# A change to a kernel

A Trainium2 kernel in raw Bass. Each change is traced through the code before it is run; then its result is given, and at the end why.

## The inputs

The reference program's inputs, by name, type and shape:

~~~text
x: float32 [8, 256, 128]
ctx_1024: float32 [8, 256, 128]
g_xattn: float32 [2]
g_ffn: float32 [2]
L0_xattn_Wq: float32 [128, 128]
L0_xattn_bq: float32 [128]
L0_xattn_Wk: float32 [128, 128]
L0_xattn_bk: float32 [128]
L0_xattn_Wv: float32 [128, 128]
L0_xattn_bv: float32 [128]
L0_xattn_Wo: float32 [128, 128]
L0_xattn_bo: float32 [128]
L0_ffn_integration_weight: float32 [128]
L0_ffn_mu: float32 [128]
L0_ffn_router_w1: float32 [128, 32]
L0_ffn_router_b1: float32 [32]
L0_ffn_router_w2: float32 [32, 8]
L0_ffn_router_b2: float32 [8]
L0_ffn_halt_w1: float32 [128, 32]
L0_ffn_halt_b1: float32 [32]
L0_ffn_halt_w2: float32 [32, 1]
L0_ffn_halt_b2: float32 [1]
L0_ffn_expert_w1: float32 [8, 256, 64]
L0_ffn_expert_b1: float32 [8, 64]
L0_ffn_expert_w2: float32 [8, 64, 384]
L0_ffn_expert_b2: float32 [8, 384]
L0_ffn_shared_w1: float32 [256, 64]
L0_ffn_shared_b1: float32 [64]
L0_ffn_shared_w2: float32 [64, 384]
L0_ffn_shared_b2: float32 [384]
L0_ffn_shared_weight: float32 []
L0_ffn_refine_w1: float32 [128, 256]
L0_ffn_refine_b1: float32 [256]
L0_ffn_refine_w2: float32 [256, 128]
L0_ffn_refine_b2: float32 [128]
L1_ffn_Wr: float32 [128, 8]
L1_ffn_br: float32 [8]
L1_ffn_W1: float32 [8, 128, 512]
L1_ffn_b1: float32 [8, 512]
L1_ffn_W2: float32 [8, 128, 512]
L1_ffn_b2: float32 [8, 512]
L1_ffn_W3: float32 [8, 512, 128]
L1_ffn_b3: float32 [8, 128]
~~~

## The kernel

This version passes the check below. Parts that the changes do not touch are left out, as marked.

~~~python
import math
from contextlib import ExitStack
import concourse.bass as bass
from concourse import mybir
F32 = mybir.dt.float32
F32R = mybir.dt.float32r
BF16 = mybir.dt.bfloat16
U32 = mybir.dt.uint32
U16 = mybir.dt.uint16
I32 = mybir.dt.int32
F8 = mybir.dt.float8e4
ALU = mybir.AluOpType
ACT = mybir.ActivationFunctionType
AX = mybir.AxisListType
B, S, D = 8, 256, 128
T = B * S
P = 128
NT = T // P
CH = 512
NC = T // CH
TC = CH // P
BC = CH // S
H, HD = 16, 8
PAIRS = H // 2
# ... lines 25 to 30 left out
ROWS = 6 * HD
# ... lines 32 to 37 left out
ONE_BF16 = 0x3F80
# ... lines 39 to 45 left out
W_BUFS, X_BUFS = 4, 8
AHEAD = 3
L = NC - 1
GR = 2 * TC
# ... lines 50 to 52 left out
    def then(self, instruction):
        instruction.then_inc(self.semaphore, 1)
        self.n += 1
    def wait(self):
        self.engine.wait_ge(self.semaphore, self.n)
def flamingo(nc, a, out):
    ctx = ExitStack()
    with ctx:
        def sb(name, shape, dt=F32):
            return ctx.enter_context(nc.sbuf_tensor(name, shape, dt))
        def sem(name):
            return ctx.enter_context(nc.semaphore(name))
# ... lines 65 to 67 left out
        ident = sb("ident", [P, P])
# ... lines 69 to 73 left out
        gates = sb("gates", [P, 4])
        tg = sb("tg", [P, 4])
# ... lines 76 to 82 left out
        eb2 = sb("eb2", [P, 3 * D])
        choice_rows = sb("choice_rows", [P, 6])
# ... lines 85 to 100 left out
        choice_sel = sb("choice_sel", [P, 2, 4, P], BF16)
        weight_sel = sb("weight_sel", [P, 2, P], BF16)
        euler = sb("euler", [P, 8])
        stage_a = ctx.enter_context(ExitStack())
        def sa(name, shape, dt=F32):
            return stage_a.enter_context(nc.sbuf_tensor(name, shape, dt))
        ctxT = sa("ctxT", [P, T])
        wqT = sa("wqT", [P, D])
        wkT = sa("wkT", [P, D])
        wvT = sa("wvT", [P, D])
        wo = sa("wo", [P, 2, D])
# ... lines 112 to 122 stand in the diff
        negmax = sa("negmax", [P, PAIRS, 2, 2])
        max_parts = sa("max_parts", [P, 2, 2, 2, 2, 4], BF16)
        maxT = sa("maxT", [16, 2, S], BF16)
        sumsT = sa("sumsT", [P, CH // 32, 32])
        recip = sa("recip", [P, CH // 32, 2])
        recips = sa("recips", [P, CH])
        attnT = sa("attnT", [P, 2, 2, S])
# ... lines 130 to 133 left out
        hidden = sm("hidden", [P, 2, 4, NC, CH])
        hidden_end = nc.sbuf_base
        chosen = sm("chosen", [P, 2, 4, NC, CH], F8)
        shared_h = sm("shared_h", [96, NC, CH])
        soft = sm("soft", [P, 3, 2, CH])
        v = sm("v", [P, NC, CH])
        weight = sm("weight", [P, 2, NC, CH])
        sig_g = sm("sig_g", [P, 3, CH])
        sig_a = sm("sig_a", [P, 3, CH])
        halt = sm("halt", [P, CH])
        unmasked = sm("unmasked", [P, 2, CH])
        routeT = sm("routeT", [P, NC, CH], BF16)
        w1t = sm("w1t", [P, 3, CH])
        w2t = sm("w2t", [P, 2, CH])
        logits = sm("logits", [P, NT, E])
        top = sm("top", [P, NT, E])
        top_at = sm("top_at", [P, NT, E], U32)
        top_atf = sm("top_atf", [P, NT, 2])
# ... lines 152 to 158 stand in the diff
        def sc(name, shape, dt=F32):
            return stage_c.enter_context(nc.sbuf_tensor(name, shape, dt))
        ctxT2 = sc("ctxT2", [P, T])
        ctxm = sc("ctxm", [P, NT, D])
        b3 = sc("b3", [E, D])
# ... lines 164 to 172 left out
        before, ones = route_b[:, 0:P], route_b[:, P:2 * P]
# ... lines 174 to 176 left out
        probs2 = sc("probs2", [P, 2, 2, S])
        probsT = sc("probsT", [P, 2, 2, S])
        negmax2 = sc("negmax2", [P, B, 2])
        sums2 = sc("sums2", [P, B, 2])
# ... lines 181 to 203 left out
        shareT = sc("shareT", [E, NC, CH])
# ... lines 205 to 212 left out
        stacked = nc.dram_tensor("stacked", [2, D, 6, T], BF16).ap()
        sorted_x = nc.dram_tensor("sorted_x", [SLOTS, ROW], F32).ap()
        sorted_y = nc.dram_tensor("sorted_y", [2 * T + SLOTS, D], F32).ap()
        psum = ctx.enter_context(nc.psum_tensor("psum", [P, 8, CH], F32))
        bank = [psum[:, i, :] for i in range(8)]
# ... lines 218 to 221 left out
        for b in range(B):
            for h in range(H):
                slots.append(("head", b, h))
                if h in MAXIMA_AFTER and b + 1 < B:
                    slots.append(("max", b + 1, MAXIMA_AFTER.index(h)))
        slot_of = {what: n for n, what in enumerate(slots)}
# ... lines 228 to 233 stand in the diff
        bo_gated = sem("bo_gated")
        xb_ready = sem("xb_ready")
        xn_ready = sem("xn_ready")
        xT_psum = sem("xT_psum")
        xT_ready = sem("xT_ready")
        qkv_psum = sem("qkv_psum")
        qk_high = sem("qk_high")
        qk_used = sem("qk_used")
        v_ready = sem("v_ready")
        parts_ready = sem("parts_ready")
        stacked_out = [sem(f"stacked_out{c}") for c in range(NC)]
        stacks_in = [sem(f"stacks_in{c}") for c in range(NC)]
        key_ones = sem("key_ones")
# ... lines 247 to 250 left out
        max_rows_in = [sem(f"max_rows_in{half}") for half in range(2)]
        s2_ready = sem("s2_ready")
        exp_done = sem("exp_done")
        pv_done = sem("pv_done")
        attn_ready = sem("attn_ready")
        y_psum = sem("y_psum")
        x1_ready = sem("x1_ready")
        dve_step = sem("dve_step")
        pool_step = sem("pool_step")
        out_done = sem("out_done")
        weights_in = sem("weights_in")
        route_zero = sem("route_zero")
# ... lines 263 to 336 left out
        N_CONSTS = 9
# ... lines 338 to 340 left out
        def chunk(c):
            return slice(c * CH, (c + 1) * CH)
# ... lines 343 to 355 left out
        def last_read(name, c, i=0):
# ... lines 357 to 359 left out
            if n < 3:
                return ((exp_done, len(slots)), (x1_ready, B - 1), (x1_ready, B))[n]
# ... lines 362 to 370 left out
            return chosen_odd_ready, 4 * (d - 1) + j // 2 + 1
        def gate_use(it, c):
            return (4 + 3 * it) * c + 4 * NC * it
        @block.sync
# ... lines 375 to 385 stand in the diff
                sp.dma_start(dst[:], a[src]).then_inc(weights_in, 16)
            for dst, src in ((rb2, "rb2"), (hb2, "hb2"), (iw, "iw"), (fb2, "fb2")):
                sp.dma_start(dst[:], a[src].partition_broadcast(P)).then_inc(weights_in, 16)
# ... lines 389 to 411 stand in the diff
                    for r in range(2):
                        row = 64 * h + ROWS + r
                        sp.dma_start(qs[row:row + 1, 4 * half:4 * half + 4, b * S:(b + 1) * S],
                                     maxT[8 * h + 4 * r:8 * h + 4 * r + 4, half, :]).then_inc(max_rows_in[half], 16)
            stack_out(0)
# ... lines 417 to 422 stand in the diff
            place_maxima(1, 0)
            stack_in(2)
            place_maxima(1, 1)
            stack_out(3)
# ... lines 427 to 429 left out
            for b in range(3, B):
                place_maxima(b, 0)
                place_maxima(b, 1)
            sp.wait_ge(x1_ready, B)
            sp.dma_start(sorted_x.rearrange("(a b) f -> a (b f)", a=16 * (SLOTS // P)),
                         a["slots"].rearrange("(a b) f -> a (b f)", a=16 * (SLOTS // P))).then_inc(slots_cleared, 16)
            sp.wait_ge(gate_psum, gate_use(1, NC))
            sp.dma_start(ctxT2[:], a["ctxT"]).then_inc(ctx2_in, 16)
            cv = a["ctx"].rearrange("(t p) f -> p t f", p=P)
            for c in range(NC):
                sp.dma_start(ctxm[:, c * TC:(c + 1) * TC, :], cv[:, c * TC:(c + 1) * TC, :]).then_inc(ctx2_in, 16)
            for dst, src in ((wr[:], a["wr"]), (br[:], a["br"].partition_broadcast(P)), (b3[:], a["b3"]), (iota8[:], a["iota8"]),
                             (route_f[:], a["route_f"]), (route_b[:].bitcast(U16), a["route_b"]), (seen[:, 0, :].bitcast(U16), a["seen0"]),
                             (xp[:, :, :, D:D + 1].rearrange("p t k o -> p (t k) o").bitcast(U32), a["home"])):
                sp.dma_start(dst, src, allow_slow_non_contiguous=True).then_inc(small2_in, 16)
            sp.wait_ge(table_ready, 1)
            def load_weights(j):
                expert = sp.value_load(table[0:1, j, 0:1], min_val=0, max_val=E - 1)
                w = a["wall"][bass.ds(expert, 1)].rearrange("o p n -> (o p) n")
                if j >= W_BUFS:
                    sp.wait_ge(gated_ready, MT * (j - W_BUFS + 1))
                sp.dma_start(wb[:, j % W_BUFS, 0:W3_AT], w[:, 0:W3_AT]).then_inc(w_in[j % W_BUFS], 16)
                if j >= W_BUFS:
                    sp.wait_ge(down_psum, j - W_BUFS + 1)
                sp.dma_start(wb[:, j % W_BUFS, W3_AT:], w[:, W3_AT:]).then_inc(w3_in[j % W_BUFS], 16)
            def load_rows(j):
                start = sp.value_load(table[0:1, j, 1:2], min_val=0, max_val=SLOTS - P)
                if j >= X_BUFS:
                    sp.wait_ge(yb_out[j % X_BUFS], 16 * (j // X_BUFS))
                sp.dma_start(xb[:, j % X_BUFS, :], sorted_x[bass.ds(start, P), :]).then_inc(xb_in[j % X_BUFS], 16)
            load_weights(0)
            for c in range(NC):
                sp.wait_ge(rows_out[c], 16 * GR)
# ... lines 463 to 470 left out
            for i in range(X_BUFS):
                sp.wait_ge(yb_out[i], 16 * len(range(i, BLOCKS, X_BUFS)))
            ov = out.rearrange("(t p) f -> p t f", p=P)
            yv = sorted_y[0:2 * T, :].rearrange("(k t p) f -> k p t f", k=2, p=P)
            for c in range(NC):
                for k in range(2):
                    sp.dma_start(back[:, c * TC:(c + 1) * TC, k, :], yv[k, :, c * TC:(c + 1) * TC, :]).then_inc(back_in[c], 16)
            for c in range(NC):
                sp.wait_ge(added, c + 1)
                sp.dma_start(ov[:, c * TC:(c + 1) * TC, :], x[:, c * TC:(c + 1) * TC, :]).then_inc(out_done, 16)
            sp.wait_ge(out_done, 16 * NC)
        @block.gpsimd
        def _(pool):
# ... lines 484 to 499 left out
            steps.wait()
            slot_view = v_aug[:].rearrange("p b k (g a j) c -> p (b k g) a j c", a=2, j=4)
            for s in range(2):
                steps.then(nc.gpsimd.memset(slot_view[:, :, s, :, 16 * s + HD:16 * s + 2 * HD], 1.0))
# ... lines 504 to 517 stand in the diff
                steps.then(nc.gpsimd.tensor_tensor(shared_w[:, 1:2], euler[:, 4:5], shared_w[:, 0:1], ALU.pow))
                for i in range(3):
                    part = eb2_parts[:, 0, :]
                    steps.then(nc.gpsimd.tensor_copy(part, eb2[:]))
                    steps.wait()
                    for k in range(2):
                        rows = choice_rows[:, 3 * k + i:3 * k + i + 1]
                        if i == 0:
                            steps.then(nc.gpsimd.tensor_scalar(eb2_rows[:, k, :], part, rows, None, ALU.mult))
                        else:
                            steps.then(nc.gpsimd.tensor_scalar(eb2_parts[:, 1, :], part, rows, None, ALU.mult))
# ... lines 529 to 531 left out
                    if i < 2:
                        steps.then(nc.gpsimd.tensor_tensor(eb2[:], eb2[:], part, ALU.subtract))
# ... lines 534 to 538 left out
            for b in range(B):
# ... lines 540 to 543 left out
                for s in range(2):
                    dst = v_aug[:, b % BC].rearrange("p k (g a j) c -> p (k g) a j c", a=2, j=4)
                    src = v_all[:, 2 * b:2 * b + 2].rearrange("p t (g a j) d -> p (t g) a j d", a=2, j=4)
                    nc.gpsimd.tensor_copy(dst[:, :, s, :, 16 * s:16 * s + HD], src[:, :, s]).then_inc(v_aug_ready, 1)
                if b == 1:
                    add_output_bias()
                    scale_weights()
# ... lines 551 to 556 stand in the diff
                tc = slice(c * TC, (c + 1) * TC)
                nc.gpsimd.tensor_tensor(exp_gap[:, tc], euler[:, 0:TC], gap[:, tc], ALU.pow).then_inc(exp_gap_ready, 1)
            for c in range(NC):
                pool.wait_ge(chosen_ready, 8 + 4 * c)
                pool.wait_ge(chosen_odd_ready, 4 * c)
# ... lines 562 to 565 left out
            for c in range(NC):
# ... lines 567 to 570 left out
                steps.then(nc.gpsimd.tensor_tensor(xc, xc, fb2[:].rearrange("p (o f) -> p o f", o=1).to_broadcast([P, TC, D]), ALU.add))
# ... lines 572 to 598 left out
                home = xb[:, j % X_BUFS, D:D + 1].bitcast(U32)
                nc.gpsimd.indirect_dma_start(sorted_y, bass.IndirectOffsetOnAxis(ap=home, axis=0), yb[:, j % X_BUFS, :],
                                             None).then_inc(yb_out[j % X_BUFS], 16)
        @block.scalar
        def _(act):
# ... lines 604 to 621 stand in the diff
                nc.scalar.copy(xT[:, chunk(c)], bank[min(c, 2)][:]).then_inc(xT_ready, 1)
            for n, (what, b, h) in enumerate(slots):
                act.wait_ge(s2_ready, n + 1)
                if what == "max":
                    if b:
                        act.wait_ge(max_rows_in[h], 64 * b)
                    nc.scalar.copy(maxT[:, h, :], s2[n % 2].bitcast(BF16)[0:16, 0:S]).then_inc(exp_done, 1)
                else:
# ... lines 630 to 632 left out
                    nc.scalar.activation(probs[:, g % 2, h % 4, :, :], s2[n % 2].rearrange("p (k q) -> p k q", k=2), ACT.Exp,
                                         scale=float(HD) ** -0.5).then_inc(exp_done, 1)
                    if b == B - 1 and h in COPY_AFTER:
# ... lines 636 to 638 left out
            def first_gelu(c, j):
                m = 5 * c + j
                act.wait_ge(hidden_psum, m + 1)
                if j < 4:
                    nc.scalar.activation(hidden[:, 1, j, c, :], bank[m % 2][:], ACT.Gelu, bias=eb1[:, j:j + 1]).then_inc(gelu_done, 1)
                else:
                    nc.scalar.activation(shared_h[:, c, :], bank[m % 2][0:96, :], ACT.Gelu, bias=sb1[:, 0:1]).then_inc(gelu_done, 1)
            def router_gelu(rows, n):
                act.wait_ge(router_psum, n)
                nc.scalar.activation(router_h[rows, :], bank[3][rows, :], ACT.Gelu, bias=rb1[rows, 0:1]).then_inc(router_h_ready, 1)
            def copy_route(c):
                act.wait_ge(routeT_psum, c + 1)
                nc.scalar.copy(routeT[:, c, :], routing_bank("routeT", c).bitcast(BF16)[:, 0:CH]).then_inc(routeT_ready, 1)
# ... lines 652 to 654 left out
            def keep_weights(c):
                for k in range(2):
                    act.wait_ge(weight_psum, 2 * c + k + 1)
                    nc.scalar.copy(weight[:, k, c, :], routing_bank("weight", c, k)).then_inc(weight_ready, 1)
# ... lines 659 to 676 left out
            def gelus(c):
                n = NC + c
                for j in range(4):
# ... lines 680 to 683 left out
                    nc.scalar.activation(unmasked[:, e % 2, :], bank[(5 * n + j) % 2][:], ACT.Gelu, bias=eb1[:, j:j + 1]).then_inc(gelu_done, 1)
                act.wait_ge(hidden_psum, 5 * n + 5)
                nc.scalar.activation(shared_h[:, c, :], bank[(5 * n + 4) % 2][0:96, :], ACT.Gelu, bias=sb1[:, 0:1]).then_inc(gelu_done, 1)
            def softplus(it, c):
                for k in range(3):
# ... lines 689 to 693 left out
                    nc.scalar.activation(t, t, ACT.Ln, bias=1.0).then_inc(ln_done, 1)
            def sigmoids(it, c):
# ... lines 696 to 701 left out
                for i, (dst, bias) in enumerate(outs):
                    w = gate_use(it, c) + i
                    act.wait_ge(gate_psum, w + 1)
                    nc.scalar.activation(dst[:] if i == 0 else dst, bank[5 + w % 3][:], ACT.Sigmoid, bias=bias).then_inc(sigmoid_done, 1)
# ... lines 706 to 713 left out
            for c in range(NC):
                for m in range(2):
# ... lines 716 to 718 left out
                    nc.scalar.activation(w2t[:, m, :], bank[m][:], ACT.Gelu, bias=fb1[:, m:m + 1]).then_inc(refine_h_ready, 1)
            for c in range(NC):
                act.wait_ge(xT_psum, 2 * NC + c + 1)
                nc.scalar.copy(xT[:, chunk(c)], bank[4 + c][:]).then_inc(xT_ready, 1)
            def copy_xT3(c):
                act.wait_ge(xT_psum, 3 * NC + c + 1)
                nc.scalar.copy(xT[:, chunk(c)], bank[6][:]).then_inc(xT_ready, 1)
                tc = slice(c * TC, (c + 1) * TC)
                nc.scalar.copy(xp[:, tc, 1, 0:D], xp[:, tc, 0, 0:D]).then_inc(second_rows, 1)
# ... lines 728 to 731 left out
            for b in range(B + 1):
# ... lines 733 to 736 left out
                if b < B:
# ... lines 738 to 740 left out
                    for q in range(2):
                        last = nc.scalar.activation(probs2[:, b % 2, q, :], bank[b % 2][:, q * S:(q + 1) * S], ACT.Exp,
                                                    bias=negmax2[:, b, q:q + 1], accum_out=sums2[:, b, q:q + 1])
                    last.then_inc(exp2_done, 1)
                if b > 0:
# ... lines 746 to 748 left out
                    nc.scalar.copy(probsT[:, (b - 1) % 2, :, :].rearrange("p k q -> p (k q)"), bank[2 + (b - 1) % 2][:]).then_inc(probsT_ready, 1)
# ... lines 750 to 752 left out
            for c in range(NC):
                act.wait_ge(shareT_psum, c + 1)
                nc.scalar.copy(shareT[:, c, :], bank[4 + c % 2][0:E, :]).then_inc(shareT_ready, 1)
            def copy_rowsT(j):
# ... lines 757 to 759 left out
                nc.scalar.copy(xbT[:, j % 2, :], bank[6 + j % 2][:, 0:P]).then_inc(xbT_ready, 1)
            copy_rowsT(0)
            copy_rowsT(1)
            for j in range(BLOCKS):
# ... lines 764 to 766 left out
                for m in range(MT):
                    nc.scalar.activation(silu_g[:, j % 2, m, :], bank[j % 2][:, m * P:(m + 1) * P], ACT.Silu,
                                         bias=wb[:, j % W_BUFS, B1_AT + m:B1_AT + m + 1]).then_inc(silu_done, 1)
# ... lines 770 to 772 left out
        def _(dve):
# ... lines 774 to 781 left out
            def layer_norm_apply(c, n):
                dve.wait_ge(rstd_ready, n)
                for t in range(c * TC, (c + 1) * TC):
                    last = nc.vector.tensor_scalar(xn[:, t, :], x[:, t, :], meanvar[:, t, 0:1], rstd[:, t:t + 1],
                                                   ALU.subtract, ALU.mult)
                last.then_inc(xn_ready, 1)
            def layer_norm_rows(c):
                dve.wait_ge(rstd_ready, 3 * NC + c + 1)
                for t in range(c * TC, (c + 1) * TC):
                    last = nc.vector.tensor_scalar(xp[:, t, 0, 0:D], x[:, t, :], meanvar[:, t, 0:1], rstd[:, t:t + 1],
                                                   ALU.subtract, ALU.mult)
                last.then_inc(xn_ready, 1)
            for c in range(NC):
                dve.wait_ge(x_in[c], 16)
                layer_norm_stats(c)
                if c == 0:
                    layer_norm_apply(0, 1)
            for c in range(1, NC):
                layer_norm_apply(c, c + 1)
            dve.wait_ge(consts_in, 16 * N_CONSTS)
# ... lines 802 to 823 stand in the diff
                i = s1[n % 2][0]
                nc.vector.tensor_reduce(negmax[:, p].rearrange("p h q -> p (h q)"), psum[:, i:i + 2, :].rearrange("p h (q k) -> p (h q) k", q=2),
                                        AX.X, ALU.max, negate=True).then_inc(max_done, 1)
            def split_maxima(b, half):
                dve.wait_ge(max_done, PAIRS * b + 4 * half + 4)
                if b:
                    dve.wait_ge(s2_ready, slot_of["max", b - 1, half] + 1)
                high, low = (max_parts[:, half, :, :, r, :] for r in range(2))
                exact = negmax[:, 4 * half:4 * half + 4].rearrange("p c h q -> p q h c")
                steps.then(nc.vector.tensor_copy(high, exact))
                steps.wait()
                nc.vector.tensor_tensor(low, exact, high, ALU.subtract).then_inc(max_parts_ready, 1)
            def normalise(b):
                dve.wait_ge(pv_done, GROUPS * (b + 1))
                if b >= 2:
                    dve.wait_ge(y_psum, b - 1)
# ... lines 840 to 843 left out
                steps.then(nc.vector.reciprocal(recip[:], sumsT[:, :, HD::2 * HD]))
                steps.wait()
                steps.then(nc.vector.transpose(recips[:], recip[:].rearrange("p i (a o) -> p i a o", o=1).to_broadcast([P, CH // 32, 2, 16])))
                steps.wait()
                nc.vector.tensor_tensor(attnT[:, b % 2].rearrange("p h q -> p (h q)"), o[b % 2], recips[:], ALU.mult).then_inc(attn_ready, 1)
            def residual(b):
                dve.wait_ge(y_psum, b + 1)
# ... lines 851 to 853 left out
                nc.vector.scalar_tensor_tensor(xb, o[b % 2][:, 0:2 * D], tg[:, 0:1], xb, ALU.mult, ALU.add).then_inc(x1_ready, 1)
            def maxima_of(n):
                if n < B * PAIRS:
                    b, p = n // PAIRS, n % PAIRS
# ... lines 858 to 862 left out
            for b in range(B):
                for p in range(PAIRS):
# ... lines 865 to 868 left out
                    if b > 1 and b % BC == 1:
                        if p == 3:
                            dve.wait_ge(x1_ready, b - 1)
                            layer_norm_stats(b // BC - 1)
# ... lines 873 to 878 stand in the diff
                tc = slice(c * TC, (c + 1) * TC)
                dve.wait_ge(logits_psum, c + 1)
                nc.vector.tensor_tensor(logits[:, tc, :], routing_bank("logits", c)[:, 0:TC * E].rearrange("p (t e) -> p t e", e=E),
                                        rb2[:].rearrange("p (o e) -> p o e", o=1).to_broadcast([P, TC, E]), ALU.add).then_inc(logits_read, 1)
# ... lines 883 to 886 left out
                nc.vector.tensor_tensor(gap[:, tc], top[:, tc, 1], top[:, tc, 0], ALU.subtract).then_inc(gap_ready, 1)
# ... lines 888 to 892 left out
                for k in range(2):
                    steps.then(nc.vector.tensor_tensor(route[:, tc, 32 * k:32 * k + 24],
                                                       iota24[:].rearrange("p (o e) -> p o e", o=1).to_broadcast([P, TC, 24]),
                                                       top_atf[:, tc, k:k + 1].to_broadcast([P, TC, 24]), ALU.is_equal))
            def weigh_choices(c):
                tc = slice(c * TC, (c + 1) * TC)
# ... lines 899 to 908 left out
                for r in range(3):
                    part = route[:, tc, 64 + r:P:32]
# ... lines 911 to 918 left out
            dve.wait_ge(x1_ready, B)
# ... lines 920 to 922 left out
            dve.wait_ge(route_zero, 1)
# ... lines 924 to 937 left out
            def mask_first(it, c):
# ... lines 939 to 941 left out
                for j in range(4):
                    e = 4 * (NC * it + c) + j
                    dve.wait_ge(gelu_done, 5 * (NC * it + c) + j + 1)
                    src = unmasked[:, e % 2, :] if it else hidden[:, 1, j, c, :]
                    nc.vector.tensor_tensor(hidden[:, 0, j, c, :], src, chosen[:, 0, j, c, :], ALU.mult).then_inc(masked_first, 1)
# ... lines 947 to 1040 left out
            for c in range(NC):
# ... lines 1042 to 1046 left out
                nc.vector.scalar_tensor_tensor(xc, bank[2 + c % 2][:], tg[:, 2:3], xc, ALU.mult, ALU.add).then_inc(x2_ready, 1)
# ... lines 1048 to 1063 left out
            def choose(c):
# ... lines 1065 to 1067 left out
                nc.vector.tensor_tensor(lg, bank[7][:, c * TC * E:(c + 1) * TC * E].rearrange("p (t e) -> p t e", e=E),
                                        br[:].rearrange("p (o e) -> p o e", o=1).to_broadcast([P, TC, E]), ALU.add).then_inc(counts_read, 1)
# ... lines 1070 to 1074 left out
                nc.vector.tensor_tensor(gap2[:, tc], top2[:, tc, 1], top2[:, tc, 0], ALU.subtract).then_inc(gap2_ready, 1)
# ... lines 1076 to 1087 left out
            def weights_of(c):
# ... lines 1089 to 1096 left out
                nc.vector.scalar_tensor_tensor(second, gap2[:, tc], tg[:, 3:4], exps, ALU.mult, ALU.mult).then_inc(weighed, 1)
# ... lines 1098 to 1152 left out
            steps.then(nc.vector.tensor_tensor(shares[:], is_top[:], xp[:, :, :, D + 1:ROW].to_broadcast([P, NT, 2, E]),
# ... lines 1154 to 1178 left out
            for c in range(NC):
                dve.wait_ge(back_in[c], 32)
                tc = slice(c * TC, (c + 1) * TC)
                steps.then(nc.vector.tensor_tensor(x[:, tc, :], x[:, tc, :], back[:, tc, 0, :], ALU.add))
                steps.wait()
# ... lines 1184 to 1190 stand in the diff
                if c >= 2:
                    pe.wait_ge(qk_high, 4 * (c - 1))
                    pe.wait_ge(v_ready, c - 1)
                for t in range(TC):
                    last = nc.tensor.transpose(bk[0][:, t * P:(t + 1) * P], xn[:, c * TC + t, :], ident[:])
# ... lines 1196 to 1207 stand in the diff
                    pe.wait_ge(max_done, n - 1)
                for q in range(2):
                    for h in range(2):
                        last = nc.tensor.matmul(bank[s1[n % 2][h]][:, q * S:(q + 1) * S],
                                                qs[64 * h:64 * h + ROWS, p, b * S + q * P:b * S + (q + 1) * P],
                                                ks[64 * h:64 * h + ROWS, p, b * S:(b + 1) * S], start=True, stop=True)
                last.then_inc(s1_ready, 1)
            def transpose_maxima(b, half):
                n = slot_of["max", b, half]
                pe.wait_ge(max_parts_ready, 2 * b + half + 1)
                if n >= 2:
                    pe.wait_ge(exp_done, n - 1)
                for q in range(2):
                    last = nc.tensor.transpose(s2[n % 2].bitcast(BF16)[0:16, q * P:(q + 1) * P],
                                               max_parts[:, half, q].rearrange("p h r c -> p (h r c)"), identb[:])
                last.then_inc(s2_ready, 1)
            def scores_by_key(b, h):
# ... lines 1225 to 1229 left out
                rows = slice(64 * (h % 2), 64 * (h % 2) + ROWS + 2)
                for k in range(2):
                    last = nc.tensor.matmul(s2[n % 2][:, k * S:(k + 1) * S],
                                            ks[rows, h // 2, b * S + k * P:b * S + (k + 1) * P],
                                            qs[rows, h // 2, b * S:(b + 1) * S], start=True, stop=True)
                last.then_inc(s2_ready, 1)
            def weigh_values(b, g):
# ... lines 1237 to 1241 left out
                for k in range(2):
                    for j in range(4):
                        last = nc.tensor.matmul(o[b % 2][32 * j:32 * j + 32, (g // 2) * S:(g // 2 + 1) * S],
# ... lines 1245 to 1247 left out
            def keep_busy(dst, times, first=False):
                for _ in range(times):
                    nc.tensor.matmul(dst, identb[:], parts[:, 0, 0, 0, 0:S], start=first, stop=False, skip_group_check=True)
            def project(b):
                pe.wait_ge(attn_ready, b + 1)
                for q in range(2):
                    for half in range(2):
                        last = nc.tensor.matmul(o[b % 2][:, q * D:(q + 1) * D], attnT[:, b % 2, half, q * P:(q + 1) * P], wo[:, half, :],
                                                start=(half == 0), stop=(half == 1))
                last.then_inc(y_psum, 1)
            def transpose_chunk(c, norm, at):
                pe.wait_ge(xn_ready, NC * norm + c + 1)
                for t in range(TC):
                    last = nc.tensor.transpose(bank[at][:, t * P:(t + 1) * P], xn[:, c * TC + t, :], ident[:])
                last.then_inc(xT_psum, 1)
            def router(c):
                if c == 0:
                    pe.wait_ge(weights_in, 16 * N_WEIGHTS)
                pe.wait_ge(xT_ready, NC + c + 1)
# ... lines 1267 to 1277 stand in the diff
            for b in range(B):
                for h in range(H):
                    scores_by_key(b, h)
                    if h in MAXIMA_AFTER and b + 1 < B:
# ... lines 1282 to 1284 left out
                    if h in PAIR_AFTER:
                        n = PAIRS * b + LEAD + PAIR_AFTER.index(h)
                        if n < B * PAIRS:
                            if n % (BC * PAIRS) == 0:
                                pe.wait_ge(stacks_in[n // (BC * PAIRS)], 64)
                            if b and h in FILL:
                                if h == 0 and b >= 2:
                                    pe.wait_ge(x1_ready, b - 1)
                                keep_busy(o[b % 2][:, S:2 * S], FILL[h])
                            scores_by_query(n // PAIRS, n % PAIRS)
                    if b == B - 2 and 8 <= h <= 12:
                        keep_busy(o[b % 2][:, S:2 * S], 1)
                    if b == B - 1:
                        if h == 0:
                            pe.wait_ge(x1_ready, b - 1)
                            pe.wait_ge(max_done, PAIRS * B)
                        if h <= 12:
                            keep_busy(o[b % 2][:, S:2 * S], 1)
# ... lines 1303 to 1317 left out
            def hidden_unit(it, c, j):
# ... lines 1319 to 1323 left out
                if j < 4:
                    w, dst = ew1[:, :, j * P:(j + 1) * P], bank[m % 2][:]
                else:
                    w, dst = sw1, bank[m % 2][0:96, :]
# ... lines 1328 to 1337 left out
            def transpose_route(c):
                pe.wait_ge(route_ready, c + 1)
                pe.wait_ge(*last_read("routeT", c))
                dst = routing_bank("routeT", c).bitcast(BF16)
# ... lines 1342 to 1363 left out
            pe.wait_ge(xT_ready, NC + L)
# ... lines 1365 to 1384 left out
            def controller(dst, k, part, c):
                cols = slice(part * D, (part + 1) * D)
# ... lines 1387 to 1402 left out
            def gate_parts(it, c):
                for i in range(7 if it else 4):
                    w = gate_use(it, c) + i
                    if w == 0:
                        pe.wait_ge(weight_ready, 2 * NC)
                        pe.wait_ge(chosen_odd_ready, 4 * L)
                    if w >= 3:
                        pe.wait_ge(sigmoid_done, w - 2)
                    dst = bank[5 + w % 3][:]
# ... lines 1412 to 1424 left out
            for c in range(NC):
# ... lines 1426 to 1428 left out
                for m in range(2):
                    if c:
                        pe.wait_ge(refine_h_ready, 2 * (c - 1) + m + 1)
                    nc.tensor.matmul(bank[m][:], fw1[:, m * P:(m + 1) * P], xT[:, chunk(c)], start=True, stop=True).then_inc(refine_psum, 1)
# ... lines 1433 to 1465 left out
            def route_ranks(c):
# ... lines 1467 to 1472 left out
                dst = bank[7][:, at:at + GR * E].rearrange("p (g e) -> p g e", e=E)
# ... lines 1474 to 1520 left out
            pe.wait_ge(x3_ready, B)
# ... lines 1522 to 1536 left out
            def rows_T(j):
# ... lines 1538 to 1542 left out
                nc.tensor.transpose(bank[6 + j % 2][:, 0:P], xb[:, j % X_BUFS, 0:D], ident[:]).then_inc(xbT_psum, 1)
# ... lines 1544 to 1573 left out
def lay_out(i, np):
    x = i["x"].reshape(T, D)
    context = i["ctx_1024"].reshape(T, D)
    wo = np.zeros((4, 2, 16, 2, D), np.float32)
    wo[:, :, :HD] = i["L0_xattn_Wo"].reshape(D, 2, 2, 4, HD).transpose(3, 2, 4, 1, 0)
    f = {k[len("L0_ffn_"):]: v for k, v in i.items() if k.startswith("L0_ffn_")}
    choice_rows = np.zeros((P, 6), np.float32)
    choice_sel = np.zeros((P, 2, 4, P), np.uint16)
    weight_sel = np.zeros((P, 2, P), np.uint16)
    eb2 = np.zeros((P, 3 * D), np.float32)
    for k in range(2):
        for r in range(3):
            choice_rows[32 * k + E * r:32 * k + E * r + E, 3 * k + r] = 1
            eb2[32 * k + E * r:32 * k + E * r + E] = f["expert_b2"]
        for e in range(E):
            choice_sel[32 * k + e, k, e // 2, HID * (e % 2):HID * (e % 2) + HID] = ONE_BF16
        weight_sel[64 + 32 * k:67 + 32 * k, k] = ONE_BF16
    sw1 = np.zeros((P, 2, 96), np.float32)
    sw1[:, :, :HID] = f["shared_w1"].reshape(2, P, HID).transpose(1, 0, 2)
    sw1[:, 0, HID:] = f["halt_w1"]
    sw2 = np.zeros((96, 3 * D), np.float32)
# ... lines 1595 to 1600 stand in the diff
    route_f = np.concatenate([(REGION * e8[:, None] + P * np.arange(16)).ravel(), (e8[None, :] <= e8[:, None]).ravel(),
                              blocks, P * blocks]).astype(np.float32)
    route_b = np.zeros((P, 2 * P), np.uint16)
    route_b[:, 0:P] = ONE_BF16 * np.triu(np.ones((P, P), np.uint16), 1)
    route_b[:, P:] = ONE_BF16
    seen0 = np.ascontiguousarray(np.broadcast_to((REGION // P * e8).astype(np.float32).view(np.uint32) >> 16, (P, E))).astype(np.uint16)
    home = (np.arange(2, dtype=np.uint32)[None, None, :] * T + np.arange(NT, dtype=np.uint32)[None, :, None] * P
            + np.arange(P, dtype=np.uint32)[:, None, None]).reshape(P, 2 * NT, 1)
    return {
# ... lines 1610 to 1616 stand in the diff
        "fw1": f["refine_w1"], "fb1": f["refine_b1"].reshape(2, P).T, "fw2": f["refine_w2"].reshape(2, P, D).transpose(1, 0, 2),
        "wall": np.concatenate([i["L1_ffn_W1"], i["L1_ffn_W2"], i["L1_ffn_b1"].reshape(E, MT, P).transpose(0, 2, 1),
                                i["L1_ffn_b2"].reshape(E, MT, P).transpose(0, 2, 1),
                                i["L1_ffn_W3"].reshape(E, MT, P, D).transpose(0, 2, 1, 3).reshape(E, P, MT * D)], 2),
        "slots": slots, "route_f": np.broadcast_to(route_f, (P, route_f.size)), "route_b": route_b, "seen0": seen0, "home": home,
        "b3": i["L1_ffn_b3"], "wr": i["L1_ffn_Wr"], "br": i["L1_ffn_br"],
        "iota8": np.broadcast_to(np.arange(E, dtype=np.float32), (P, E)),
        "iw": f["integration_weight"], "fb2": f["refine_b2"],
        "x": x, "ctx": context, "ctxT": context.T, "ident": np.eye(P, dtype=np.float32),
        "wqT": i["L0_xattn_Wq"].T, "wkT": i["L0_xattn_Wk"].T, "wvT": i["L0_xattn_Wv"].T,
        "wo": wo.reshape(P, 2, D), "key_ones": np.full((2, PAIRS * T), ONE_BF16, np.uint16),
        "qk_bias": np.stack([i["L0_xattn_bq"], i["L0_xattn_bk"]], 1),
        "bv": i["L0_xattn_bv"], "bo": i["L0_xattn_bo"],
        "gates": np.broadcast_to(np.concatenate([i["g_xattn"], i["g_ffn"]]), (P, 4)),
# ... lines 1631 to 1651 left out
~~~

## The check

Each version is built for the chip and then run in the instruction-level simulator with its race detector on. The run must end, and the outputs must be finite and agree with the reference within bounds. A version can fail by a data race, a semaphore race, a deadlock, NaN or inf, wrong values, a read of memory that it has not written, or a refusal by the build. The simulator fills memory that was never written with NaN and refuses most reads of bytes that still belong to an earlier tile.

## Change 1, to the kernel above

~~~diff
--- before.py
+++ after.py
@@ -112,11 +112,12 @@
         qk_bias = sa("qk_bias", [P, 2])
         bv = sa("bv", [P, D])
         bo = sa("bo", [P, D])
-        qk = sa("qk", [P, 2, CH])
+        qk = sa("qk", [P, L, 2, CH])
         rest = sa("rest", [P, 2, CH])
         parts = sa("parts", [P, NC, 2, 3, CH], BF16)
-        qs = sa("qs", [P, PAIRS, T], BF16)
-        ks = sa("ks", [P, PAIRS, T], BF16)
+        stacks = sa("stacks", [P, 2, PAIRS, T], BF16)
+        qs, ks = stacks[:, 0], stacks[:, 1]
+        stack_sel = sa("stack_sel", [P, 2, 2, 3, P], BF16)
         v_all = xT[:].rearrange("p (t h d) -> p t h d", h=H, d=HD)
         v_aug = sa("v_aug", [P, BC, 2, H, 32])
         probs = sa("probs", [P, 2, 4, 2, S])
@@ -152,7 +153,7 @@
         gap = sm("gap", [P, NT])
         exp_gap = sm("exp_gap", [P, NT])
         shares1 = sm("shares1", [P, NT, 2])
-        router_h = w1t[:, 0, :]
+        router_h = w2t[:, 0, :]
         route = w1t[:, 1:3, :].rearrange("p a n -> p (a n)").bitcast(BF16).rearrange("p (t n) -> p t n", n=P)
         stage_b.close()
         stage_c = ExitStack()
@@ -228,6 +229,10 @@
         consts_in = sem("consts_in")
         x_in = [sem(f"x_in{c}") for c in range(NC)]
         ctx_in = sem("ctx_in")
+        ident_in = sem("ident_in")
+        ctx_rest_in = sem("ctx_rest_in")
+        stack_psum = sem("stack_psum")
+        first_stacks = sem("first_stacks")
         stats_ready = sem("stats_ready")
         rstd_ready = sem("rstd_ready")
         tg_ready = sem("tg_ready")
@@ -375,11 +380,15 @@
         def _(sp):
             xv = a["x"].rearrange("(t p) f -> p t f", p=P)
             sp.dma_start(x[:, 0:TC, :], xv[:, 0:TC, :]).then_inc(x_in[0], 16)
-            for dst, src in ((ident, a["ident"]), (wqT, a["wqT"]), (wkT, a["wkT"]), (wvT, a["wvT"])):
+            sp.dma_start(ident[:], a["ident"]).then_inc(ident_in, 16)
+            sp.dma_start(ctxT[:, 0:CH], a["ctxT"][:, 0:CH]).then_inc(ctx_in, 16)
+            for dst, src in ((wkT, a["wkT"]), (wvT, a["wvT"]), (wqT, a["wqT"])):
                 sp.dma_start(dst[:], src).then_inc(consts_in, 16)
-            sp.dma_start(ctxT[:], a["ctxT"]).then_inc(ctx_in, 16)
-            for c in range(1, NC):
+            sp.dma_start(x[:, TC:2 * TC, :], xv[:, TC:2 * TC, :]).then_inc(x_in[1], 16)
+            sp.dma_start(ctxT[:, CH:T], a["ctxT"][:, CH:T]).then_inc(ctx_rest_in, 16)
+            for c in range(2, NC):
                 sp.dma_start(x[:, c * TC:(c + 1) * TC, :], xv[:, c * TC:(c + 1) * TC, :]).then_inc(x_in[c], 16)
+            sp.dma_start(stack_sel[:].bitcast(U16), a["stack_sel"]).then_inc(consts_in, 16)
             for dst, src in ((rw1, "rw1"), (rw2, "rw2"), (rb1, "rb1"), (ew1, "ew1"), (eb1, "eb1"), (ew2, "ew2"), (eb2, "eb2"),
                              (choice_rows, "choice_rows"), (sw1, "sw1"), (sb1, "sb1"), (sw2, "sw2"), (sb2, "sb2"), (hw2, "hw2"),
                              (mu, "mu"), (iota24, "iota24"), (fw1, "fw1"), (fb1, "fb1"), (fw2, "fw2")):
@@ -389,23 +398,29 @@
             sp.dma_start(shared_w[:, 0:1], a["shared_w"].partition_broadcast(P)).then_inc(weights_in, 16)
             sp.dma_start(choice_sel[:].bitcast(U16), a["choice_sel"]).then_inc(weights_in, 16)
             sp.dma_start(weight_sel[:].bitcast(U16), a["weight_sel"]).then_inc(weights_in, 16)
-            for h in range(2):
-                sp.dma_start(ks[64 * h + ROWS:64 * h + ROWS + 2, :, :].bitcast(U16), a["key_ones"].rearrange("r (p n) -> r p n", p=PAIRS)).then_inc(key_ones, 16)
+            def key_rows_of_ones():
+                sp.wait_ge(first_stacks, PAIRS)
+                for h in range(2):
+                    sp.dma_start(ks[64 * h + ROWS:64 * h + ROWS + 2, :, :].bitcast(U16), a["key_ones"].rearrange("r (p n) -> r p n", p=PAIRS)).then_inc(key_ones, 16)
+            def stacked_columns(c):
+                return slice(c * CH + (0 if c else S), (c + 1) * CH)
             def stack_out(c):
                 sp.wait_ge(parts_ready, c + 1)
-                pc = parts[:, c]
+                pc = parts[:, c, :, :, 0 if c else S:CH]
+                cols = stacked_columns(c)
                 for s, r0, r1, lo in ((0, 0, 3, 0), (0, 3, 4, 2), (0, 4, 6, 1)):
-                    sp.dma_start(stacked[s, :, r0:r1, chunk(c)], pc[:, s, lo:lo + r1 - r0, :]).then_inc(stacked_out[c], 16)
+                    sp.dma_start(stacked[s, :, r0:r1, cols], pc[:, s, lo:lo + r1 - r0, :]).then_inc(stacked_out[c], 16)
                 for r0, r1, part in ((0, 3, 2), (3, 5, 1), (5, 6, 0)):
-                    sp.dma_start(stacked[1, :, r0:r1, chunk(c)],
-                                 pc[:, 1, part:part + 1, :].to_broadcast([P, r1 - r0, CH])).then_inc(stacked_out[c], 16)
+                    sp.dma_start(stacked[1, :, r0:r1, cols],
+                                 pc[:, 1, part:part + 1, :].to_broadcast([P, r1 - r0, CH if c else S])).then_inc(stacked_out[c], 16)
             def stack_in(c):
                 sp.wait_ge(stacked_out[c], 96)
+                cols = stacked_columns(c)
                 for h in range(2):
                     rows = slice(64 * h, 64 * h + ROWS)
                     view = stacked.rearrange("s (p a d) r n -> s a (d r) p n", a=2, d=HD)
-                    sp.dma_start(qs[rows, :, chunk(c)], view[0, h, :, :, chunk(c)]).then_inc(stacks_in[c], 16)
-                    sp.dma_start(ks[rows, :, chunk(c)], view[1, h, :, :, chunk(c)]).then_inc(stacks_in[c], 16)
+                    sp.dma_start(qs[rows, :, cols], view[0, h, :, :, cols]).then_inc(stacks_in[c], 16)
+                    sp.dma_start(ks[rows, :, cols], view[1, h, :, :, cols]).then_inc(stacks_in[c], 16)
             def place_maxima(b, half):
                 sp.wait_ge(exp_done, slot_of["max", b, half] + 1)
                 for h in range(2):
@@ -417,6 +432,7 @@
             stack_in(0)
             stack_out(1)
             stack_in(1)
+            key_rows_of_ones()
             place_maxima(0, 0)
             place_maxima(0, 1)
             stack_out(2)
@@ -504,14 +520,13 @@
             steps.wait()
             def add_output_bias():
                 pool.wait_ge(bo_gated, 1)
-                pool.wait_ge(parts_ready, NC)
+                pool.wait_ge(parts_ready, 2)
                 for c in range(NC):
                     pool.wait_ge(xn_ready, c + 1)
                     xc = x[:, c * TC:(c + 1) * TC, :]
                     nc.gpsimd.tensor_tensor(xc, xc, bo[:].rearrange("p (o f) -> p o f", o=1).to_broadcast([P, TC, D]), ALU.add).then_inc(xb_ready, 1)
             def scale_weights():
                 pool.wait_ge(weights_in, 16 * N_WEIGHTS)
-                nc.gpsimd.memset(route, 0.0).then_inc(route_zero, 1)
                 steps.then(nc.gpsimd.memset(euler[:, 0:4], math.e))
                 steps.then(nc.gpsimd.memset(euler[:, 4:8], 1.0 / math.e))
                 steps.wait()
@@ -551,6 +566,8 @@
                 if b > BC and b % BC == 0:
                     rstd_of_chunk(1, b // BC - 2)
             rstd_of_chunk(1, NC - 2)
+            pool.wait_ge(y_psum, B)
+            nc.gpsimd.memset(route, 0.0).then_inc(route_zero, 1)
             rstd_of_chunk(1, NC - 1)
             for c in range(NC):
                 pool.wait_ge(gap_ready, c + 1)
@@ -604,18 +621,22 @@
             for dst, src in ((qk_bias, a["qk_bias"]), (gates, a["gates"]), (bv, a["bv"].partition_broadcast(P)),
                              (bo, a["bo"].partition_broadcast(P)), (wo, a["wo"])):
                 act.dma_start(dst[:], src).then_inc(consts_in, 16)
-            act.wait_ge(consts_in, 16 * N_CONSTS)
-            nc.scalar.activation(tg[:], gates[:], ACT.Tanh).then_inc(tg_ready, 1)
             for c in range(NC):
                 act.wait_ge(xT_psum, c + 1)
                 nc.scalar.copy(xT[:, chunk(c)], bank[4 * (c % 2)][:]).then_inc(xT_ready, 1)
+                if c == 0:
+                    act.wait_ge(consts_in, 16 * N_CONSTS)
+                    nc.scalar.activation(tg[:], gates[:], ACT.Tanh).then_inc(tg_ready, 1)
                 act.wait_ge(qkv_psum, c + 1)
+                if c == L:
+                    act.wait_ge(parts_ready, 1)
                 for s in range(2):
-                    if c >= 1:
-                        act.wait_ge(qk_used, 2 * (c - 1) + s + 1)
                     ps = bank[4 * (c % 2) + 1 + s]
-                    nc.scalar.activation(qk[:, s, :], ps[:], ACT.Identity, bias=qk_bias[:, s:s + 1]).then_inc(qk_high, 1)
+                    nc.scalar.activation(qk[:, c % L, s, :], ps[:], ACT.Identity, bias=qk_bias[:, s:s + 1]).then_inc(qk_high, 1)
                     nc.scalar.activation(parts[:, c, s, 2, :], ps[:], ACT.Identity, bias=qk_bias[:, s:s + 1]).then_inc(qk_high, 1)
+            for p in range(PAIRS):
+                act.wait_ge(stack_psum, p + 1)
+                nc.scalar.copy(stacks[0:64 + ROWS, :, p, 0:S], bank[4 + p % 2][0:64 + ROWS, :].rearrange("p (s n) -> p s n", s=2)).then_inc(first_stacks, 1)
             def copy_columns(c):
                 act.wait_ge(xT_psum, NC + c + 1)
                 act.wait_ge(v_aug_ready, 4 * (c + 1))
@@ -802,22 +823,33 @@
             steps.then(nc.vector.tensor_copy(identb[:], ident[:]))
             dve.wait_ge(tg_ready, 1)
             nc.vector.tensor_scalar(bo[:], bo[:], tg[:, 0:1], None, ALU.mult).then_inc(bo_gated, 1)
-            for c in range(NC):
+            def keep_values(c):
                 dve.wait_ge(qkv_psum, c + 1)
                 vb = bank[4 * (c % 2) + 3][:].rearrange("p (t f) -> p t f", f=D)
                 nc.vector.tensor_tensor(v_all[:, c * TC:(c + 1) * TC].rearrange("p t h d -> p t (h d)"), vb,
                                         bv[:].rearrange("p (o f) -> p o f", o=1).to_broadcast([P, TC, D]), ALU.add).then_inc(v_ready, 1)
-                for s in range(2):
-                    pc = parts[:, c, s]
-                    dve.wait_ge(qk_high, 4 * c + 2 * s + 2)
-                    nc.vector.tensor_tensor(rest[:, s, :], qk[:, s, :], pc[:, 2, :], ALU.subtract).then_inc(qk_used, 1)
-                    dve.wait_ge(qk_used, 2 * c + s + 1)
-                    steps.then(nc.vector.tensor_copy(pc[:, 1, :], rest[:, s, :]))
-                    steps.wait()
-                    last = nc.vector.tensor_tensor(pc[:, 0, :], rest[:, s, :], pc[:, 1, :], ALU.subtract)
-                    if s == 0:
-                        steps.then(last)
-                last.then_inc(parts_ready, 1)
+            def split(c, s):
+                pc = parts[:, c, s]
+                dve.wait_ge(qk_high, 4 * c + 2 * s + 2)
+                if c or s:
+                    dve.wait_ge(parts_ready, c)
+                nc.vector.tensor_tensor(rest[:, s, :], qk[:, c % L, s, :], pc[:, 2, :], ALU.subtract).then_inc(qk_used, 1)
+                dve.wait_ge(qk_used, 2 * c + s + 1)
+                steps.then(nc.vector.tensor_copy(pc[:, 1, :], rest[:, s, :]))
+                steps.wait()
+                last = nc.vector.tensor_tensor(pc[:, 0, :], rest[:, s, :], pc[:, 1, :], ALU.subtract)
+                if s == 0:
+                    steps.then(last)
+                else:
+                    last.then_inc(parts_ready, 1)
+            keep_values(0)
+            split(0, 0)
+            split(0, 1)
+            keep_values(1)
+            split(1, 0)
+            keep_values(2)
+            split(1, 1)
+            keep_values(L)
             def maxima(b, p):
                 n = PAIRS * b + p
                 dve.wait_ge(s1_ready, n + 1)
@@ -873,6 +905,8 @@
                         if p == (4 if b == B - 1 else 6):
                             layer_norm_apply(b // BC - 1, NC + b // BC)
                     maxima_of(PAIRS * b + LEAD + p)
+                    if b < 2 and p in (1, 4):
+                        split(2 + b, p // 4)
             normalise(B - 1)
             residual(B - 1)
             def choose_experts(c):
@@ -1184,7 +1218,7 @@
                 nc.vector.tensor_tensor(x[:, tc, :], x[:, tc, :], back[:, tc, 1, :], ALU.add).then_inc(added, 1)
         @block.tensor
         def _(pe):
-            pe.wait_ge(consts_in, 16 * N_CONSTS)
+            pe.wait_ge(ident_in, 16)
             for c in range(NC):
                 bk = [bank[4 * (c % 2) + i] for i in range(4)]
                 pe.wait_ge(xn_ready, c + 1)
@@ -1196,12 +1230,24 @@
                 last.then_inc(xT_psum, 1)
                 if c == 0:
                     pe.wait_ge(ctx_in, 16)
+                    pe.wait_ge(consts_in, 16 * N_CONSTS)
+                if c == 1:
+                    pe.wait_ge(ctx_rest_in, 16)
                 nc.tensor.matmul(bk[2][:], wkT[:], ctxT[:, chunk(c)], start=True, stop=True)
                 for t in range(TC):
                     n = (c * TC + t) * P
                     nc.tensor.matmul(bk[3][:, t * D:(t + 1) * D], ctxT[:, n:n + P], wvT[:], start=True, stop=True)
                 pe.wait_ge(xT_ready, c + 1)
                 nc.tensor.matmul(bk[1][:], wqT[:], xT[:, chunk(c)], start=True, stop=True).then_inc(qkv_psum, 1)
+            def stack_pair(p):
+                rows = slice(32 * (p // 2), 32 * (p // 2) + 32)
+                if p >= 2:
+                    pe.wait_ge(first_stacks, p - 1)
+                for s in range(2):
+                    for i in range(3):
+                        last = nc.tensor.matmul(bank[4 + p % 2][:, s * S:(s + 1) * S], stack_sel[rows, p % 2, s, i, :], parts[rows, 0, s, i, 0:S],
+                                                start=(i == 0), stop=(i == 2))
+                last.then_inc(stack_psum, 1)
             def scores_by_query(b, p):
                 n = PAIRS * b + p
                 if n >= 2:
@@ -1267,11 +1313,20 @@
                 nc.tensor.matmul(bank[3][32 * c:32 * c + 32, :], rw1[:], xT[:, chunk(c)], start=True, stop=True).then_inc(router_psum, 1)
             pe.wait_ge(qk_high, 4 * NC)
             pe.wait_ge(v_ready, NC)
-            pe.wait_ge(stacks_in[0], 64)
             pe.wait_ge(parts_ready, 1)
+            stack_pair(0)
+            stack_pair(1)
             for n in range(LEAD):
                 keep_busy(o[n % 2][:, S:2 * S], 2, True)
+                if n < PAIRS:
+                    pe.wait_ge(first_stacks, n + 1)
+                if n == PAIRS:
+                    pe.wait_ge(stacks_in[0], 64)
                 scores_by_query(n // PAIRS, n % PAIRS)
+                if n + 2 < PAIRS:
+                    stack_pair(n + 2)
+                if n in (5, 9):
+                    pe.wait_ge(first_stacks, PAIRS - 1 + n // 8)
                 if n in (5, 9):
                     transpose_maxima(0, n // 8)
             pe.wait_ge(key_ones, 32)
@@ -1595,6 +1650,13 @@
     sw2[:HID] = f["shared_w2"]
     hw2 = np.zeros((96, P), np.float32)
     hw2[HID:] = f["halt_w2"]
+    stack_sel = np.zeros((4, 2, 2, HD, 2, 2, 3, P), np.uint16)
+    for s, rows in enumerate(((0, 1, 2, 2, 1, 2), (2, 2, 2, 1, 1, 0))):
+        for r, part in enumerate(rows):
+            for pair in range(2):
+                for half in range(2):
+                    for d in range(HD):
+                        stack_sel[:, pair, half, d, pair, s, part, 64 * half + 6 * d + r] = ONE_BF16
     slots = np.zeros((SLOTS, ROW), np.float32)
     slots[:, D] = (2 * T + np.arange(SLOTS, dtype=np.uint32)).view(np.float32)
     e8, blocks = np.arange(E), np.arange(BLOCKS)
@@ -1610,7 +1672,7 @@
         "rw1": f["router_w1"], "rw2": np.tile(f["router_w2"], (4, 1)), "rb1": np.tile(f["router_b1"], 4)[:, None], "rb2": f["router_b2"],
         "ew1": f["expert_w1"].transpose(1, 0, 2).reshape(2, P, E * HID).transpose(1, 0, 2),
         "eb1": f["expert_b1"].reshape(4, P).T, "ew2": f["expert_w2"].reshape(4, P, 3 * D).transpose(1, 0, 2),
-        "eb2": eb2, "choice_rows": choice_rows, "choice_sel": choice_sel, "weight_sel": weight_sel,
+        "eb2": eb2, "choice_rows": choice_rows, "choice_sel": choice_sel, "stack_sel": stack_sel.reshape(P, 2, 2, 3, P), "weight_sel": weight_sel,
         "sw1": sw1, "sb1": np.concatenate([f["shared_b1"], f["halt_b1"]])[:, None], "sw2": sw2,
         "sb2": f["shared_b2"].reshape(3, P).T, "hw2": hw2, "hb2": f["halt_b2"], "mu": f["mu"][:, None],
         "shared_w": f["shared_weight"].reshape(1), "iota24": np.broadcast_to(np.tile(np.arange(E, dtype=np.float32), 3), (P, 24)),
~~~

### Trace

1. Hunks in order.
- `qk` gets L=3 slots. `qs`, `ks` become halves of `stacks`. `stack_sel` is new.
- `router_h` moves from `w1t` to `w2t`.
- New semaphores: `ident_in`, `ctx_rest_in`, `stack_psum`, `first_stacks`.
- SP loads: `ident` moves from `consts_in` to `ident_in`, `ctxT` is cut in two, and `stack_sel` goes onto `consts_in`.
- `stack_out`/`stack_in` for chunk 0 shrink to columns S:CH. The ones rows are loaded later.
- Pool: `add_output_bias` waits `parts_ready` 2, and the `route` memset moves behind `y_psum` B.
- ACT: `tg` moves, `qk` is indexed `c % L`, and eight copies go from banks 4/5 into `stacks`.
- DVE: `keep_values` and `split` replace one loop, and four splits move into the attention loop.
- PE: waits `ident_in` first, adds `stack_pair`, and changes the lead loop.
- Host: `stack_sel` is built.

2. Does N_CONSTS = 9 still fit? Before: four loads on SP and five on ACT. After: wkT, wvT, wqT and stack_sel on SP plus five on ACT. That is 9, so 144 is reachable. What changed is the membership: `ident` no longer counts.

3. Stage space and aliases, assuming stages A and B share a base (lines 130 to 133 are left out). Stage A in bytes: ctxT 8192, weights 1536, wo 1024, qk_bias 8, bv and bo 1024, qk 12288, rest 4096, parts 24576, stacks 65536, stack_sel 3072, v_aug 8192, probs 16384, negmax and max_parts 256, maxT 1024, sumsT 2048, recip 128, recips 2048, attnT 4096. The end is 155528. Stage B puts w1t at 149504 and w2t at 155648. `router_h` in w2t therefore lies above stage A. `route` at 151552 to 155648 meets only attnT, whose last reader is the PE projection behind `y_psum` B. `pool.wait_ge(y_psum, B)` closes that write. DVE still has `dve.wait_ge(route_zero, 1)`.

4. `qk` reuse on ACT. c=0, 1, 2 take slots 0, 1, 2, and c=3 takes slot 0 after `act.wait_ge(parts_ready, 1)`. That increment is on the final subtract of split(0,1). DVE waited `qk_used` 1 and 2, the two readers of slot 0, before reaching it. Closed.

5. `split` order: (0,0), (0,1), (1,0), (1,1), then (2,0) and (2,1) at b=0 p=1 and 4, then (3,0) and (3,1) at b=1. `qk_used` targets are 1 to 8 in order. `rest[:,0]` for split(1,0): its last reader was counted in steps and met by the `steps.wait()` of split(0,1). `rest[:,1]` for split(1,1): `dve.wait_ge(parts_ready, 1)` covers it. The Trainium skill warns that DVE needs such waits on itself, and they are present.

6. PSUM in the projection loop. At c=2 PE waits `qk_high` 4 and `v_ready` 1; at c=3, 8 and 2. DVE does keep_values(1) before split(1,0) and keep_values(2) before split(1,1), so neither wait forms a cycle. The last, keep_values(L), follows `qkv_psum` 4.

7. `stack_pair`, p=0: partitions 0 to 31, selector [32,128], moving [32,256], both bf16, output bank 4 columns 0:256 then 256:512. Each three-matmul group finishes before the next starts, so a second start flag clears only bits. p=1 uses bank 5. p=2 changes row tile to 32:64 in bank 4 after `first_stacks` 1, so ACT has read it. p=7: bank 5, `first_stacks` 6. Banks 4 and 5 were drained before by `qk_high` 16. The s2 bank numbers are left out, but the waits 7 and 8 at n=5 and n=9 match p=6 in bank 4 and p=7 in bank 5 if s2 is those.

8. Selector values. q rows take parts (0,1,2,2,1,2), equal to the DMA cuts lo 0, 2, 1. k rows take (2,2,2,1,1,0), equal to the broadcast list. Input partition order is (group, pair, half, d), output row 64*half+6*d+r, which matches `(d r)`. Rows not selected come out zero, not unwritten.

9. ACT copies 112 partitions, including rows 48 and 49 of both stacks. Could they erase ones or maxima? `sp.wait_ge(first_stacks, PAIRS)` puts the ones after all eight copies, and `place_maxima` waits for `exp_done`, later on ACT. The DMA of chunk 0 writes only columns 256:512, disjoint from 0:256. PE waits `stacks_in[0]` at n=8, the first pair of b=1. Closed.

10. Cycle search. SP: stack_out(0), stack_out(1) need parts 1 and 2, made before attention. Key ones need eight ACT copies, which need PE pairs; PE issues pair 7 at n=5. stack_out(2) needs parts 3 from b=0 p=4, and stack_out(3) needs parts 4 from b=1 p=4. Neither chunk is needed before n=32. Pool asks only parts 2 at b=1. No cycle appears in the printed lines.

11. ACT moves Tanh after `xT_psum` 1. DVE needs `tg_ready` before keep_values(0); ACT reaches it without needing DVE beyond `xn_ready`. No cycle.

12. Who reads `ident`? PE, first wait `pe.wait_ge(ident_in, 16)`: good. DVE too: line 801 `dve.wait_ge(consts_in, 16 * N_CONSTS)`, then line 802 `steps.then(nc.vector.tensor_copy(identb[:], ident[:]))`. The load is now `sp.dma_start(ident[:], a["ident"]).then_inc(ident_in, 16)`. No DVE wait on `ident_in` is added in any hunk.

13. Is the copy ordered some other way? PE and then ACT carry the order into `tg_ready` (PE waits `ident_in`, `xT_psum` 1, ACT Tanh), but `dve.wait_ge(tg_ready, 1)` stands after the copy. Earlier DVE waits are `x_in[c]` and `rstd_ready`, and `ident_in` is new with PE its only waiter. The SP loads on `consts_in` were issued later on the same queue, yet the Trainium skill's DMA page says completion is not FIFO per issuing engine and only the full 16 means all data landed. So 144 on `consts_in` says nothing about `ident`. The write of `ident` and the DVE read are unordered on every schedule.

14. The split `ctxT`: chunk 0 behind `ctx_in`, chunks 1 to 3 behind `ctx_rest_in` at c=1. Both closed, which leaves `ident` the one load whose second reader lost its wait.

15. Weighing: the fault of step 12 is structural and comes early, before attention. In simulated time the small load probably lands well before the copy, so values would be right; a race detector should object to the missing edge. The remaining doubt is whether it credits queue order among SP loads. The forecast is a data race on `ident`, between its load and the DVE copy to `identb`.

Verdict before the run: it fails with a data race (chance of passing: 19 in 100).

### Result

The version passed the check.

## Why change 1 passed

A near version failed with a data race:

~~~text
RaceCondition: Single-core race (core 0)
WRITE(sumsT) without proper synchronization with prior op WRITE(w1t) which is Pool instruction #26, but this WRITE is only synchronized with Pool instructions through #19.
Prior Instruction I-1693 :  PL Memset wait:S[weights_in]>=400 out=[dt.bfloat16@w1t_set+1024:[[3072, 128], [1, 2048]]] mode=Const constant=0  update:S[route_zero]++1
Current Instruction I-3618 : DVE StreamTranspose wait:S[pv_done]>=4 out=[dt.float32@sumsT_set:[[512, 128], [1, 512]]] in=[dt.float32@psum_set+3072:[[4096, 128], [1, 512]]]  update:S[dve_step]++1
~~~

From that version to this one (the hunks that bear on the fault; 3 others are left out):

~~~diff
--- before.py
+++ after.py
@@ -113,5 +113,5 @@
         bv = sa("bv", [P, D])
         bo = sa("bo", [P, D])
-        qk = sa("qk", [P, NC, 2, CH])
+        qk = sa("qk", [P, L, 2, CH])
         rest = sa("rest", [P, 2, CH])
         parts = sa("parts", [P, NC, 2, 3, CH], BF16)
@@ -528,5 +528,4 @@
             def scale_weights():
                 pool.wait_ge(weights_in, 16 * N_WEIGHTS)
-                nc.gpsimd.memset(route, 0.0).then_inc(route_zero, 1)
                 steps.then(nc.gpsimd.memset(euler[:, 0:4], math.e))
                 steps.then(nc.gpsimd.memset(euler[:, 4:8], 1.0 / math.e))
@@ -568,4 +567,6 @@
                     rstd_of_chunk(1, b // BC - 2)
             rstd_of_chunk(1, NC - 2)
+            pool.wait_ge(y_psum, B)
+            nc.gpsimd.memset(route, 0.0).then_inc(route_zero, 1)
             rstd_of_chunk(1, NC - 1)
             for c in range(NC):
~~~

The near version clears `route` inside `scale_weights()`, called at `b == 1`, with attention still running. Its message names that Pool memset, `w1t_set+1024` (byte 2048 of `w1t`), and the DVE write of `sumsT`. By step 3's layout `route` covers bytes 151552 to 155648. With `qk` at NC slots, 4096 bytes more, `sumsT` lies at about 151304 to 153352, so they overlap and nothing orders Pool's write before DVE's.

With L slots `sumsT` ends at about 149256, below `route`. `attnT`, about 151432 to 155528, still lies under it. The early memset would therefore still conflict (not run). `pool.wait_ge(y_psum, B)` before the memset closes this: the last projection has read `attnT`, and the earlier normalise steps precede it. `dve.wait_ge(route_zero, 1)` orders the later DVE use.

The smaller `qk` stays right through `act.wait_ge(parts_ready, 1)`. `router_h` in `w2t`, from 155648, lies above stage A's end at 155528. The near run shows only the `sumsT` pair. The layout assumes a shared stage base and ignores padding.

On a chip. No chip run of this version is shown, and a pass in the simulator leaves that open.

The trace in hindsight. Step 13 went wrong: "The write of `ident` and the DVE read are unordered on every schedule." It took "completion is not FIFO per issuing engine" as the whole rule. The same skill page says each engine's semaphore increment is strongly ordered and lands after every earlier write from that SDMA engine, and its counterexample is a later k = 1 load.

Here `ident` and the later `wkT`, `wvT` and `wqT` all have 128 partitions, so k = 16. `dve.wait_ge(consts_in, 16 * N_CONSTS)` needs all nine loads in full, `wkT`'s 16 engine increments among them, each behind `ident`'s share on that engine. That likely orders the copy to `identb`. The pass is consistent with this but does not show how the checker decided. Step 12's fact stands: DVE has no wait on `ident_in`. The passing version has that shape, and by the page it is no fault. Steps 3 and 4 closed the real risks. Step 15 wrongly ranked this pair as the outcome.

To carry over. When a load gets its own semaphore but a reader still waits only on later loads of that queue, compare the engine counts k: by the skill page, a later k = 16 load's full count also covers an earlier k = 16 load. When an aliased buffer is cleared earlier or a stage grows, recompute the byte overlap with buffers still live.
